# A change to a kernel

A Trainium2 kernel in raw Bass. Each change is traced through the code before it is run; then its result is given, and at the end why.

## The inputs

From the reference program:

~~~python
kernel_name = 'mk_seq_postln_d1_jaxref_r8_07f90b'
~~~

The reference program's inputs, by name, type and shape:

~~~text
L0_attn_x: float32 [16, 256, 128]
L0_attn_Wq: float32 [128, 128]
L0_attn_Wk: float32 [128, 128]
L0_attn_Wv: float32 [128, 128]
L0_attn_Wo: float32 [128, 128]
L0_attn_W_gamma: float32 [2, 64]
L0_attn_b_gamma: float32 [2, 64]
L0_attn_W_lambda: float32 [2, 64]
L0_attn_b_lambda: float32 [2, 64]
L0_ffn_w_gate: float32 [352, 128]
L0_ffn_w_up: float32 [352, 128]
L0_ffn_w_down: float32 [128, 352]
~~~

## The kernel

This version passes the check below. Parts that the changes do not touch are left out, as marked.

~~~python
from contextlib import ExitStack
import concourse.bass as bass
from concourse import mybir
ALU = mybir.AluOpType
ACT = mybir.ActivationFunctionType
AX = mybir.AxisListType
F32 = mybir.dt.float32
I32 = mybir.dt.int32
BF16 = mybir.dt.bfloat16
P = 128
BATCH, T, D = 16, 256, 128
H, DK = 2, 64
FF = 352
BLK = 16
TILES = BATCH * T // P
GT = 4
GW = GT * P
GROUPS = TILES // GT
SEQ = GW // T
PT = 2
PAIRS = TILES // PT
CH = [(0, P), (P, P), (2 * P, FF - 2 * P)]
FB = FF // BLK
DB = D // BLK
HW = PT * FF
NW = HW + PT * D
HB = HW // BLK
NB = NW // BLK
LN_EPS = 1e-5
NORM_MAX = 1e12
# ... lines 31 to 39 left out
MID = P // 2 - 1
MARKS = 2 * GT
# ... lines 42 to 45 left out
def postln_block(nc, xT_d, x_d, wqkv_d, wo_d, gates_d, wg_d, wu_d, wd_d, const_d, out_d):
    ctx = ExitStack()
    with ctx:
# ... lines 49 to 52 left out
        wqkv = sb("wqkv", [P, 3, P])
        wo = sb("wo", [P, P])
# ... lines 55 to 57 left out
        ident, head_ones, causal = consts[:, 0, :], consts[:, 1, :], consts[:, 2, :]
# ... lines 59 to 61 left out
        zero = sb("zero", [P, 1])
        half = sb("half", [P, GT])
        eps = sb("eps", [P, GT])
# ... lines 65 to 73 left out
        wdT = sb("wdT", [P, 3, P + 2])
        wd_sum = sb("wd_sum", [P, 3])
        xT = sb("xT", [P, GROUPS, GW])
        x = sb("x", [P, TILES, P])
        x1 = x
        q_sb = sb("q_sb", [P, 2, GW])
        v_sb = sb("v_sb", [P, 2, GW])
        k_sq = sb("k_sq", [P, GW])
        ss_log = sb("ss_log", [P, GW])
        k_rn = sb("k_rn", [P, GW])
        kn = sb("kn", [P, 2, GW])
        e_lam = sb("e_lam", [P, GW])
        e_gam = sb("e_gam", [P, GW])
        one_plus = sb("one_plus", [P, GW])
        inv_rho = sb("inv_rho", [P, GW])
        log_inv = sb("log_inv", [P, GW])
        rho = sb("rho", [P, GW])
        cum = sb("cum", [P, GW])
        cent = sb("cent", [P, GW])
        gap_tail = sb("gap_tail", [P, SEQ])
        gap = sb("gap", [P, SEQ])
        cum_max = sb("cum_max", [P, P])
        marks = sb("marks", [P, GROUPS * MARKS])
# ... lines 97 to 108 left out
        fall = sb("fall", [P, 2, GW])
        wr = sb("wr", [P, GW])
        u_sb = sb("u_sb", [P, 2, SEQ, 3, P])
        uT = sb("uT", [P, 2, SEQ, 3, P])
        a_sb = sb("a_sb", [P, 2, 2 * SEQ, 3, P])
        yT = sb("yT", [P, 2, GW])
        res = sb("res", [P, 2, GT, P])
        stats = sb("stats", [P, GT, 6])
        mv = sb("mv", [P, 2, GT, 2])
        var_eps = sb("var_eps", [P, 2, GT])
        rstd = sb("rstd", [P, 2, GT])
# ... lines 120 to 128 left out
        h_sum = sb("h_sum", [P, PT, FF])
# ... lines 130 to 134 left out
        silu = sb("silu", [P, 2, PT, FF])
        hqT = sb("hqT", [P, 2, PT, 3, P])
        res2 = sb("res2", [P, 2, PT, P + 2])
        squares = sb("squares", [P, PT, P])
        sum_sq = sb("sum_sq", [P, 2, PT])
        var_eps2 = sb("var_eps2", [P, PT])
        rstd2 = sb("rstd2", [P, 2, PT])
# ... lines 142 to 165 stand in the diff
            x_normed h_normed x_stepped h_stepped h_based x_summed h_summed x_rounded h_rounded x_quantised h_quantised h_turned h_copied down
            res2_done squared2 eps2_added rstd2_done shift2_done normed2
            stored_a stored_b
            marked spanned reached gate_reached judged counted far_known
            slow_x slow_proj slow_sq slow_ss slow_log slow_rn slow_kn slow_exp slow_plus slow_inv slow_rho
            slow_wr slow_zero slow_sel slow_rows slow_in slow_state slow_prod slow_sum slow_y slow_out
            slow_res slow_stat slow_agg slow_eps slow_pow slow_shift slow_x1""".split()
        S = {n: sem(n) for n in names}
        first_run = {}
        def after(eng, name, count):
            if isinstance(count, int) and count <= 0:
                return
            eng.wait_ge(S[name], count + first_run.get(name, 0))
        def cols(buf, p):
            return buf[:, p, :]
# ... lines 181 to 186 left out
        def over_tile_blocks(scales):
            n = scales.shape[-1] // PT
            return tiles(scales).unsqueeze(3).to_broadcast([P, PT, n, BLK])
        def over_blocks(scales):
            n = scales.shape[-1]
            return scales.unsqueeze(2).to_broadcast([P, n, BLK])
        def all_steps(eng, step, step2):
            for j in range(4):
                step(j, j % 2, j // 2)
            with eng.Fori(2, GROUPS // 2) as i:
                step(2 * i, 0, i)
                step(2 * i + 1, 1, i)
# ... lines 199 to 206 stand in the diff
        def ffn_steps(eng, step, first=0):
            for j in range(first, 8):
                step(j, j % 2, j // 2)
            with eng.Fori(4, PAIRS // 2) as i:
                step(2 * i, 0, i)
                step(2 * i + 1, 1, i)
            for j in range(PAIRS, PAIRS + 6):
                step(j, j % 2, j // 2)
        def live2(j, lag):
            return not isinstance(j, int) or lag <= j < PAIRS + lag
        def batch(j):
            return (0 if live2(j, 2) else HW), (NW if live2(j, 0) else HW)
        def second_run(eng, step):
# ... lines 220 to 239 left out
        def _(sp):
# ... lines 241 to 251 left out
            sp.dma_start(xT[:, 2:GROUPS, :].rearrange("p g t -> p (g t)"), xT_d[:, 2 * GW:]).then_inc(S["loaded_xr"], 16)
            sp.dma_start(wo[:, :], wo_d).then_inc(S["loaded_wo"], 16)
            sp.dma_start(x[:, :, :], x_d.rearrange("(t p) d -> p t d", p=P)).then_inc(S["loaded_xtok"], 16)
            def step(j, p, i):
                if not live2(j, 6):
                    return
                g = j - 6
                after(sp, "normed2", g + 1)
                dst = out_d[bass.ts(g, PT * P), :].rearrange("(t p) d -> p t d", p=P)
                sp.dma_start(dst, y_out[:, p]).then_inc(S[("stored_a", "stored_b")[p]], 16)
            ffn_steps(sp, step)
            sp.wait_ge(S["stored_a"], 8 * PAIRS)
            sp.wait_ge(S["stored_b"], 8 * PAIRS)
            with if_too_far(sp):
                sp.dma_start(x[:, :, :], x_d.rearrange("(t p) d -> p t d", p=P)).then_inc(S["slow_x"], 16)
                second_run(sp, step)
                sp.wait_ge(S["stored_a"], 16 * PAIRS)
                sp.wait_ge(S["stored_b"], 16 * PAIRS)
        @block.tensor
        def _(pe):
            pe.wait_ge(S["loaded_w"], 32)
            pe.wait_ge(S["loaded_c"], 16)
# ... lines 274 to 341 stand in the diff
                    pe.wait_ge(S["q_copied"], GROUPS)
                    for part in range(2):
                        for c, (_, rows) in enumerate(CH):
# ... lines 345 to 369 stand in the diff
                    after(pe, "x_quantised", g + 1)
                    after(pe, "x_copied", g)
                    after(pe, "h_copied", 2 * (g - 4) + 1)
                    for t in range(PT):
                        mm = pe.transpose(ps_xt[:, t * P:(t + 1) * P], b_q[:, q, HW + t * P:HW + (t + 1) * P], ident)
                    mm.then_inc(S["x_turned"], 1)
                def turn_h(t):
                    for c, (at, rows) in enumerate(CH):
                        mm = pe.transpose(ps_ht[0:rows, t, c * P:(c + 1) * P],
                                          b_q[:, p, t * FF + at:t * FF + at + rows], ident)
                    mm.then_inc(S["h_turned"], 1)
                def up(t):
                    return pe.matmul(ps_up[o][:, t, :], xqT[:, o, t, :], wuT[:, :], start=True, stop=True)
                if isinstance(j, int) and j == 1:
                    turn_x(0, 0)
                if live2(j, 1):
# ... lines 386 to 388 left out
                    for t in range(PT):
                        mm = pe.matmul(ps_g[:, t, :], xqT[:, o, t, :], wgT[:, :], start=True, stop=True)
                    mm.then_inc(S["gate_up"], 1)
# ... lines 392 to 410 left out
                if live2(j, 4):
                    g = j - 4
                    after(pe, "h_copied", 2 * (g + 1))
                    for t in range(PT):
# ... lines 415 to 417 left out
                        mm = pe.matmul(ps_dn[:, t, 0:P], ident,
# ... lines 419 to 422 left out
            with if_too_far(pe):
                pe.wait_ge(S["slow_x"], 16)
                with pe.Fori(0, GROUPS) as g:
# ... lines 426 to 429 left out
                    pe.matmul(ps[:, 2, :], wqkv[:, 2, :], rhs, start=True, stop=True).then_inc(S["slow_proj"], 1)
                    pe.wait_ge(S["slow_sq"], g + 1)
                    pe.matmul(ps[:, 3, :], head_ones, k_sq[:, :], start=True, stop=True).then_inc(S["slow_ss"], 1)
                    with pe.Fori(0, DK) as n:
                        pe.wait_ge(S["slow_sel"], g * DK + n + 1)
                        pe.wait_ge(S["slow_prod"], g * DK + n + 1)
                        pe.matmul(ps[:, 4, :], row_sel[:, :], v_sb[:, 0, :], start=True, stop=True)
                        pe.matmul(ps[:, 5, :], row_sel[:, :], q_sb[:, 0, :], start=True, stop=True).then_inc(S["slow_rows"], 1)
                    pe.wait_ge(S["slow_y"], g + 1)
                    for t in range(GT):
                        mm = pe.matmul(ps[:, 6, t * P:(t + 1) * P], yT[:, 0, t * P:(t + 1) * P], wo[:, :],
                                       start=True, stop=True, skip_group_check=True)
                    mm.then_inc(S["slow_out"], 1)
                pe.wait_ge(S["slow_x1"], GROUPS + 1)
                second_run(pe, step2)
        @block.scalar
        def _(act):
# ... lines 447 to 460 stand in the diff
                                         bias=gates[:, 1:2]).then_inc(S["lam_exp"], 1)
                    after(act, "inv_done", g)
                    nc.scalar.activation(e_gam[:, :], cols(kn, o), ACT.Exp, scale=neg_gates[:, 2:3],
# ... lines 464 to 524 stand in the diff
                    after(act, "x_turned", g + 1)
                    after(act, "gate_up", 2 * (g - 1))
                    nc.scalar.copy(xqT[:, q].rearrange("p t k -> p (t k)"), ps_xt).then_inc(S["x_copied"], 1)
                if isinstance(j, int) and j == 1:
                    copy_x(0, 0)
                if live2(j, 5):
# ... lines 531 to 533 left out
                    nc.scalar.copy(res2[:, o], ps_dn).then_inc(S["res2_done"], 1)
                if live2(j, 0):
                    after(act, "x_normed", j + 1)
                    after(act, "x_rounded", j)
                    nc.scalar.activation(x_step[:, :], x_norm[:, :], ACT.Square, scale=STEP_GAIN).then_inc(S["x_stepped"], 1)
# ... lines 539 to 543 left out
                if live2(j, 2):
# ... lines 545 to 550 left out
                    nc.scalar.activation(h_magic[:, :, :], h_step[:, :, :], ACT.Identity,
                                         bias=step_base[:, 0:1]).then_inc(S["h_based"], 1)
# ... lines 553 to 564 left out
                if live2(j, 5):
                    g = j - 5
                    after(act, "res2_done", g + 1)
                    for t in range(PT):
                        sq = nc.scalar.activation(squares[:, t, :], res2[:, o, t, 0:P], ACT.Square, scale=ROOT_P,
                                                  bias=res2[:, o, t, P + 1:P + 2], accum_out=sum_sq[:, o, t:t + 1])
                    sq.then_inc(S["squared2"], 1)
                if live2(j, 6):
# ... lines 573 to 575 left out
                    for t in range(PT):
                        last = nc.scalar.activation(y_out[:, p, t, :], res2[:, p, t, 0:P], ACT.Identity,
                                                    scale=rstd2[:, p, t:t + 1], bias=shift2[:, p, t:t + 1])
                    last.then_inc(S["normed2"], 1)
            all_steps(act, step, step2)
            with if_too_far(act):
                nc.scalar.preload_act_table_set("natural_log_exp_and_others")
                with act.Fori(0, GROUPS) as g:
# ... lines 584 to 591 left out
                    nc.scalar.activation(k_rn[:, :], ss_log[:, :], ACT.Exp, scale=-0.5,
                                         bias=norm_bias[:, 0:1]).then_inc(S["slow_rn"], 1)
                    act.wait_ge(S["slow_kn"], g + 1)
                    nc.scalar.activation(e_lam[:, :], kn[:, 0, :], ACT.Exp, scale=gates[:, 0:1], bias=gates[:, 1:2])
                    nc.scalar.activation(e_gam[:, :], kn[:, 0, :], ACT.Exp, scale=neg_gates[:, 2:3],
                                         bias=neg_gates[:, 3:4]).then_inc(S["slow_exp"], 1)
# ... lines 598 to 600 left out
        def _(dve):
# ... lines 602 to 633 left out
            def judge_reach():
                dve.wait_ge(S["marked"], GROUPS)
# ... lines 636 to 639 left out
                v.tensor_tensor(s3[:, :, 1], m3[:, :, 1], m3[:, :, 0], ALU.subtract).then_inc(S["spanned"], 1)
                v.tensor_reduce(reach[:, 1:2], m3[:, :, 1], AX.X, ALU.max).then_inc(S["reached"], 1)
                dve.wait_ge(S["spanned"], 1)
                v.tensor_reduce(reach[:, 0:1], spans[:, :], AX.X, ALU.max).then_inc(S["reached"], 1)
                s4 = spans[:, :].rearrange("p (s h) -> p s h", h=4)
                v.tensor_tensor(m4[:, :, 0], s4[:, :, 1], s4[:, :, 2], ALU.add).then_inc(S["spanned"], 1)
                dve.wait_ge(S["spanned"], 2)
                v.tensor_reduce(reach[:, 2:3], m4[:, :, 0], AX.X, ALU.max).then_inc(S["reached"], 1)
                v.tensor_tensor(abs_gates[:, :], gates[:, :], neg_gates[:, :], ALU.max).then_inc(S["gate_reached"], 1)
                dve.wait_ge(S["gate_reached"], 1)
                v.tensor_tensor(gate_reach[:, 0:1], abs_gates[:, 0:1], gates[:, 1:2], ALU.add)
                v.tensor_tensor(gate_reach[:, 1:2], abs_gates[:, 2:3], gates[:, 3:4], ALU.subtract).then_inc(S["gate_reached"], 1)
                dve.wait_ge(S["gate_reached"], 2)
                v.tensor_reduce(reach[:, 3:4], gate_reach[:, :], AX.X, ALU.max).then_inc(S["reached"], 1)
                dve.wait_ge(S["reached"], 4)
                v.tensor_tensor(reach[:, :], reach[:, :], reach_gain[:, :], ALU.mult).then_inc(S["reached"], 1)
                dve.wait_ge(S["reached"], 5)
# ... lines 657 to 682 stand in the diff
                    after(dve, "fall_done", g + 1)
# ... lines 684 to 715 stand in the diff
                        dve.wait_ge(S["loaded_xtok"], 16)
                    after(dve, "o_proj", g + 1)
# ... lines 718 to 760 stand in the diff
                        v.tensor_scalar(wdT[:, 0:2, at], wd_sum[:, 0:2], gain, None, ALU.mult)
                        mean = v.tensor_scalar(wdT[0:CH[2][1], 2, at:at + 1], wd_sum[0:CH[2][1], 2:3], gain, None,
                                               ALU.mult)
                    mean.then_inc(S["w_mean"], 1)
            def step2(j, p, i):
                o = p ^ 1
                if isinstance(j, int) and j < 6 and j % 2 == 0:
                    dve.wait_ge(S["x1_done"], j // 2 + 1)
                if isinstance(j, int) and j == 5:
                    dve.wait_ge(S["x1_done"], GROUPS)
                if live2(j, 2):
# ... lines 772 to 774 left out
                    v.tensor_tensor(ps_up[p], silu[:, p], ps_up[p], ALU.mult).then_inc(S["hidden"], 1)
# ... lines 776 to 832 left out
            with if_too_far(dve):
                v.memset(one_plus[:, :], 0.0).then_inc(S["slow_prod"], 1)
                with dve.Fori(0, GROUPS) as g:
# ... lines 836 to 850 left out
                    with dve.Fori(0, DK) as n:
# ... lines 852 to 854 left out
                        for s in range(SEQ):
                            seq = slice(s * T, (s + 1) * T)
# ... lines 857 to 862 left out
                        v.tensor_tensor(y_sum[:, :], y_sum[:, :], cent[:, :], ALU.add).then_inc(S["slow_sum"], 1)
                    dve.wait_ge(S["slow_sum"], (g + 1) * (DK + 1))
                    v.tensor_scalar(yT[:, 0, :], y_sum[:, :], -1.0, None, ALU.mult).then_inc(S["slow_y"], 1)
                    dve.wait_ge(S["slow_out"], g + 1)
                    v.tensor_tensor(res[:, 0].rearrange("p t d -> p (t d)"),
                                    x[:, bass.ts(g, GT), :].rearrange("p t d -> p (t d)"), ps[:, 6, :],
                                    ALU.add).then_inc(S["slow_res"], 1)
                    dve.wait_ge(S["slow_res"], g + 1)
                    for t in range(GT):
                        st = v.bn_stats(stats[:, t, :], res[:, 0, t, :])
                    st.then_inc(S["slow_stat"], 1)
                    dve.wait_ge(S["slow_stat"], g + 1)
                    v.memset(far[:, :], 0.0)
                    for t in range(GT):
                        st = v.bn_aggr(mv[:, 0, t, :], stats[:, t, :])
                    st.then_inc(S["slow_agg"], 1)
                    dve.wait_ge(S["slow_x1"], g + 2)
                dve.wait_ge(S["slow_x1"], GROUPS + 1)
                second_run(dve, step2)
        @block.gpsimd
        def _(pool):
            gp = nc.gpsimd
# ... lines 885 to 910 stand in the diff
                if isinstance(j, int) and j == 1:
                    pool.wait_ge(S["w_cc"], 1)
                    gp.tensor_tensor(wt_flat, wc_flat, w_flat, ALU.add).then_inc(S["w_sum"], 1)
                if isinstance(j, int) and j == 2:
                    pool.wait_ge(S["w_sum"], 1)
                    gp.tensor_tensor(w_flat, wt_flat, wc_flat, ALU.subtract).then_inc(S["w_rnd"], 1)
                if isinstance(j, int) and j == 3:
                    pool.wait_ge(S["w_rnd"], 1)
                    pool.wait_ge(S["w_sc"], 1)
                    gp.tensor_tensor(blocks(wq_flat), blocks(w_flat), over_blocks(w_scale[:, :]), ALU.mult).then_inc(S["w_qd"], 1)
            def step2(j, p, i):
                o = p ^ 1
                if live2(j, 3):
                    g = j - 3
                    after(pool, "h_summed", g + 1)
                    after(pool, "h_quantised", g)
                    gp.tensor_tensor(h_round[:, :], h_magic[:, :, :].rearrange("p t f -> p (t f)"),
                                     h_sum[:, :, :].rearrange("p t f -> p (t f)"), ALU.subtract).then_inc(S["h_rounded"], 1)
                    after(pool, "h_rounded", g + 1)
                    after(pool, "h_turned", 2 * (g - 1))
                    gp.tensor_tensor(blocks(b_q[:, o, 0:HW]), blocks(h_round[:, :]),
                                     over_blocks(block_scale[:, o, 0:HB]), ALU.mult).then_inc(S["h_quantised"], 1)
                if live2(j, 0):
                    after(pool, "x_rounded", j + 1)
                    after(pool, "x_turned", j - 1)
                    gp.tensor_tensor(blocks(b_q[:, p, HW:NW]), blocks(x_round[:, p]),
                                     over_blocks(block_scale[:, p, HB:NB]), ALU.mult).then_inc(S["x_quantised"], 1)
                if live2(j, 6):
                    g = j - 6
                    after(pool, "squared2", g + 1)
                    after(pool, "normed2", g - 1)
                    gp.tensor_tensor(var_eps2[:, :], sum_sq[:, p, :], eps[:, 0:PT], ALU.add).then_inc(S["eps2_added"], 1)
                    after(pool, "eps2_added", g + 1)
                    gp.tensor_tensor(rstd2[:, p, :], var_eps2[:, :], half[:, 0:PT], ALU.pow).then_inc(S["rstd2_done"], 1)
                    after(pool, "rstd2_done", g + 1)
                    gp.tensor_tensor(shift2[:, p, :], res2[:, p, :, P], rstd2[:, p, :],
                                     ALU.mult).then_inc(S["shift2_done"], 1)
# ... lines 948 to 1003 left out
~~~

## The check

Each version is built for the chip and then run in the instruction-level simulator with its race detector on. The run must end, and the outputs must be finite and agree with the reference within bounds. A version can fail by a data race, a semaphore race, a deadlock, NaN or inf, wrong values, a read of memory that it has not written, or a refusal by the build. The simulator fills memory that was never written with NaN and refuses most reads of bytes that still belong to an earlier tile.

## Change 1, to the kernel above

~~~diff
--- before.py
+++ after.py
@@ -142,24 +142,24 @@
         shift2 = sb("shift2", [P, 2, PT])
         y_out = sb("y_out", [P, 2, PT, P])
         ps = ctx.enter_context(nc.psum_tensor("ps", [P, 8, 512], F32))
-        ps_k, ps_q, ps_v = ps[:, 0, :], ps[:, 1, :], ps[:, 2, :]
+        ps_k, ps_q, ps_v = ps[:, 0, :], ps[:, 1, :], ps[:, 7, :]
         ps_ss = ps_q
-        ps_u = [ps[:, 3, 0:3 * P], ps[:, 4, 0:3 * P]]
-        ps_y = ps[:, 3, :]
-        ps_o = ps[:, 4, :]
-        ps_a = [ps[:, b, 0:3 * P] for b in (5, 6, 7, 2)]
+        ps_u = [ps[:, 2, 0:3 * P], ps[:, 3, 0:3 * P]]
+        ps_y = ps[:, 2, :]
+        ps_o = ps[:, 3, :]
+        ps_a = ps[:, 4:8, 0:3 * P]
         ps_g = ps[:, 0:2, 0:FF]
-        ps_up = [ps[:, 2:4, 0:FF], ps[:, 4:6, 0:FF]]
-        ps_max = [ps[:, b, FF:FF + NB] for b in (2, 4)]
-        ps_inv = [ps[:, b, FF + NB:FF + 2 * NB] for b in (2, 4)]
+        ps_up = [ps[:, 4:6, 0:FF], ps[:, 2:4, 0:FF]]
+        ps_max = [ps[:, b, FF:FF + NB] for b in (4, 2)]
+        ps_inv = [ps[:, b, FF + NB:FF + 2 * NB] for b in (4, 2)]
         ps_ht = ps[:, 6:8, 0:3 * P]
         ps_xt = ps[:, 6, 0:PT * P]
         ps_dn = ps[:, 7, 0:PT * (P + 2)].rearrange("p (t n) -> p t n", t=PT)
         names = """loaded_w loaded_wo loaded_c loaded_x0 loaded_x1 loaded_xr loaded_xtok loaded_ffn pads setup
-            k_proj q_proj v_proj k_summed scored u_turned y_summed o_proj
+            k_proj q_proj v_proj k_summed scored0 scored1 u_turned y_summed o_proj
             q_copied k_squared ss_logged k_rnormed lam_exp gam_exp inv_logged rho_done fall_done grow_done
-            anchored crossed u_copied
-            k_normed plus_one inv_done cum_done centred tailed gapped written u_grown u_moved v_copied masked y_done
+            anchored crossed0 crossed1 u_copied
+            k_normed plus_one inv_done cum_done centred tailed gapped written u_grown u_moved v_copied masked0 masked1 y_done
             res_done stat_done agg_done eps_added rstd_done shifted x1_done
             w_amax w_sc w_pd w_iv w_nrm w_ex w_cc w_sum w_rnd w_qd w_turned w_copied wd_summed w_mean
             x_turned x_copied gate_up siluted hidden amaxed scaled padded inverted
@@ -199,8 +199,9 @@
             step2(0, 0, 0)
             step(GROUPS, 0, GROUPS // 2)
             step(GROUPS + 1, 1, GROUPS // 2)
+            step(GROUPS + 2, 0, GROUPS // 2 + 1)
             step2(1, 1, 0)
-            step(GROUPS + 2, 0, GROUPS // 2 + 1)
+            step(GROUPS + 3, 1, GROUPS // 2 + 1)
             ffn_steps(eng, step2, 2)
         def live(j, lag):
             return not isinstance(j, int) or lag <= j < GROUPS + lag
@@ -274,68 +275,79 @@
             def scores(g, p, s):
                 after(pe, "v_copied", g + 1)
                 after(pe, "q_copied", g + 1)
+                after(pe, ("crossed0", "crossed1")[s], g)
                 for hd in range(H):
                     n, rows = H * s + hd, slice(DK * hd, DK * hd + DK)
-                    after(pe, "crossed", 4 * (g - 1) + n + 1)
-                    pe.matmul(ps_a[n][:, 0:2 * P], v_sb[rows, p, s * T:s * T + P],
+                    pe.matmul(ps_a[:, n, 0:2 * P], v_sb[rows, p, s * T:s * T + P],
                               q_sb[rows, p, s * T:(s + 1) * T], start=True, stop=True)
                 for hd in range(H):
                     n, rows = H * s + hd, slice(DK * hd, DK * hd + DK)
-                    pe.matmul(ps_a[n][:, 2 * P:3 * P], v_sb[rows, p, s * T + P:(s + 1) * T],
-                              q_sb[rows, p, s * T + P:(s + 1) * T], start=True, stop=True).then_inc(S["scored"], 1)
+                    mm = pe.matmul(ps_a[:, n, 2 * P:3 * P], v_sb[rows, p, s * T + P:(s + 1) * T],
+                                   q_sb[rows, p, s * T + P:(s + 1) * T], start=True, stop=True)
+                mm.then_inc(S[("scored0", "scored1")[s]], 1)
             def step(j, p, i):
                 o = p ^ 1
-                if live(j, 0):
-                    g = j
-                    if isinstance(j, int) and j < 3:
-                        pe.wait_ge(S[("loaded_x0", "loaded_x1", "loaded_xr")[j]], 16)
+                if live(j, 3):
+                    g = j - 3
+                    after(pe, "u_moved", g + 1)
+                    for s in range(SEQ):
+                        after(pe, ("y_done", "res_done")[s], g)
+                        for b in range(3):
+                            mm = pe.transpose(ps_u[s][:, b * P:(b + 1) * P], u_sb[:, o, s, b, :], ident)
+                        mm.then_inc(S["u_turned"], 1)
+                if live(j, 1):
+                    g = j - 1
                     rhs = xT[:, bass.ds(g, 1), :].rearrange("p g t -> p (g t)")
-                    after(pe, "k_normed", g)
-                    pe.matmul(ps_k, wqkv[:, 1, :], rhs, start=True, stop=True).then_inc(S["k_proj"], 1)
+                    after(pe, "ss_logged", g + 1)
+                    pe.matmul(ps_q, wqkv[:, 0, :], rhs, start=True, stop=True).then_inc(S["q_proj"], 1)
                 if live(j, 2):
                     g = j - 2
+                    scores(g, p, 0)
+                if live(j, 3):
+                    g = j - 3
                     after(pe, "u_copied", 2 * (g + 1))
-                    after(pe, "crossed", 4 * (g + 1))
+                    after(pe, "crossed0", g + 1)
+                    after(pe, "crossed1", g + 1)
                     for s in range(SEQ):
                         for hd in range(H):
                             rows = slice(DK * hd, DK * hd + DK)
                             n = H * s + hd
-                            pe.matmul(ps_y[rows, s * T:s * T + P], uT[:, p, s, 0, rows], a_sb[:, p, n, 0, :],
+                            pe.matmul(ps_y[rows, s * T:s * T + P], uT[:, o, s, 0, rows], a_sb[:, o, n, 0, :],
                                       start=True, stop=True, skip_group_check=True)
-                            pe.matmul(ps_y[rows, s * T + P:(s + 1) * T], uT[:, p, s, 1, rows], a_sb[:, p, n, 1, :],
+                            pe.matmul(ps_y[rows, s * T + P:(s + 1) * T], uT[:, o, s, 1, rows], a_sb[:, o, n, 1, :],
                                       start=True, stop=False, skip_group_check=True)
-                            mm = pe.matmul(ps_y[rows, s * T + P:(s + 1) * T], uT[:, p, s, 2, rows],
-                                           a_sb[:, p, n, 2, :], start=False, stop=True, skip_group_check=True)
+                            mm = pe.matmul(ps_y[rows, s * T + P:(s + 1) * T], uT[:, o, s, 2, rows],
+                                           a_sb[:, o, n, 2, :], start=False, stop=True, skip_group_check=True)
                     mm.then_inc(S["y_summed"], 1)
+                if live(j, 0):
+                    g = j
+                    if isinstance(j, int) and j < 3:
+                        pe.wait_ge(S[("loaded_x0", "loaded_x1", "loaded_xr")[g]], 16)
+                    rhs = xT[:, bass.ds(g, 1), :].rearrange("p g t -> p (g t)")
+                    after(pe, "k_normed", g)
+                    pe.matmul(ps_k, wqkv[:, 1, :], rhs, start=True, stop=True).then_inc(S["k_proj"], 1)
+                if live(j, 3):
+                    g = j - 3
+                    if isinstance(j, int) and j == 3:
+                        pe.wait_ge(S["loaded_wo"], 16)
+                    after(pe, "y_done", g + 1)
+                    for t in range(GT):
+                        mm = pe.matmul(ps_o[:, t * P:(t + 1) * P], yT[:, o, t * P:(t + 1) * P], wo[:, :],
+                                       start=True, stop=True, skip_group_check=True)
+                    mm.then_inc(S["o_proj"], 1)
                 if live(j, 1):
-                    scores(j - 1, o, 0)
+                    g = j - 1
+                    rhs = xT[:, bass.ds(g, 1), :].rearrange("p g t -> p (g t)")
+                    after(pe, "crossed1", g)
+                    pe.matmul(ps_v, wqkv[:, 2, :], rhs, start=True, stop=True).then_inc(S["v_proj"], 1)
                 if live(j, 0):
                     g = j
                     after(pe, "k_squared", g + 1)
                     after(pe, "q_copied", g)
                     pe.matmul(ps_ss, head_ones, k_sq[:, :], start=True, stop=True).then_inc(S["k_summed"], 1)
-                if live(j, 2):
-                    g = j - 2
-                    if isinstance(j, int) and j == 2:
-                        pe.wait_ge(S["loaded_wo"], 16)
-                    after(pe, "y_done", g + 1)
-                    for t in range(GT):
-                        mm = pe.matmul(ps_o[:, t * P:(t + 1) * P], yT[:, p, t * P:(t + 1) * P], wo[:, :],
-                                       start=True, stop=True, skip_group_check=True)
-                    mm.then_inc(S["o_proj"], 1)
                 if live(j, 1):
-                    scores(j - 1, o, 1)
-                if live(j, 0):
-                    g = j
-                    after(pe, "ss_logged", g + 1)
-                    pe.matmul(ps_q, wqkv[:, 0, :], rhs, start=True, stop=True).then_inc(S["q_proj"], 1)
-                if live(j, 1):
-                    after(pe, "u_moved", j)
-                    for s in range(SEQ):
-                        after(pe, ("y_done", "res_done")[s], j - 1)
-                        for b in range(3):
-                            mm = pe.transpose(ps_u[s][:, b * P:(b + 1) * P], u_sb[:, o, s, b, :], ident)
-                        mm.then_inc(S["u_turned"], 1)
+                    g = j - 1
+                    scores(g, o, 1)
                 if isinstance(j, int) and j == GROUPS:
                     pe.wait_ge(S["w_qd"], 1)
                     pe.wait_ge(S["k_normed"], GROUPS)
@@ -345,25 +357,22 @@
                             mm = pe.transpose(ps[:, part, c * P:c * P + rows], w_q[0:rows, 3 * part + c, :],
                                               ident[0:rows, 0:rows])
                     mm.then_inc(S["w_turned"], 1)
-                if live(j, 0):
-                    g = j
-                    after(pe, "crossed", 4 * g)
-                    pe.matmul(ps_v, wqkv[:, 2, :], rhs, start=True, stop=True).then_inc(S["v_proj"], 1)
-                if isinstance(j, int) and j == GROUPS:
-                    pe.wait_ge(S["crossed"], 4 * (GROUPS - 1) + 1)
+                if isinstance(j, int) and j == GROUPS + 1:
+                    pe.wait_ge(S["crossed1"], GROUPS)
                     wq_cols = w_q[:, :, :].rearrange("p c k -> p (c k)")
                     for c, (at, rows) in enumerate(CH):
-                        mm = pe.transpose(ps[0:rows, 5, c * P:(c + 1) * P],
+                        mm = pe.transpose(ps[0:rows, 7, c * P:(c + 1) * P],
                                           wq_cols[:, 6 * P + at:6 * P + at + rows], ident)
                     mm.then_inc(S["w_turned"], 1)
             def step2(j, p, i):
                 o = p ^ 1
                 if isinstance(j, int) and j == 1 and not first_run:
-                    pe.wait_ge(S["crossed"], 4 * GROUPS)
-                    pe.wait_ge(S["y_done"], GROUPS)
+                    pe.wait_ge(S["crossed0"], GROUPS)
+                    pe.wait_ge(S["crossed1"], GROUPS)
                     pe.wait_ge(S["w_copied"], 2)
                 if isinstance(j, int) and j == 2 and not first_run:
                     pe.wait_ge(S["res_done"], GROUPS)
+                    pe.wait_ge(S["y_done"], GROUPS)
                     pe.wait_ge(S["w_copied"], 3)
                     pe.wait_ge(S["w_mean"], 1)
                 def turn_x(g, q):
@@ -447,14 +456,35 @@
             nc.scalar.preload_act_table_set("natural_log_exp_and_others")
             act.wait_ge(S["loaded_w"], 32)
             act.wait_ge(S["setup"], 1)
-            def cross(g, p, units):
-                for n in units:
-                    after(act, "masked", 4 * g + n + 1)
-                    nc.scalar.copy(a_sb[:, p, n, 1, :], ps_a[n][:, P:2 * P]).then_inc(S["crossed"], 1)
+            def cross(g, p, s):
+                after(act, ("masked0", "masked1")[s], g + 1)
+                after(act, "y_summed", g - 1)
+                nc.scalar.copy(a_sb[:, p, H * s:H * s + H, 1, :],
+                               ps_a[:, H * s:H * s + H, P:2 * P]).then_inc(S[("crossed0", "crossed1")[s]], 1)
             def step(j, p, i):
                 o = p ^ 1
+                if live(j, 3):
+                    g = j - 3
+                    after(act, "y_done", g - 1)
+                    nc.scalar.activation(cols(fall, o), cent[:, :], ACT.Exp, scale=-1.0,
+                                         bias=zero[:, 0:1]).then_inc(S["fall_done"], 1)
+                    after(act, "y_summed", g - 1)
+                    for s in range(SEQ):
+                        after(act, "u_turned", 2 * g + s + 1)
+                        nc.scalar.copy(uT[:, o, s].rearrange("p b t -> p (b t)"), ps_u[s]).then_inc(S["u_copied"], 1)
+                if live(j, 2):
+                    g = j - 2
+                    after(act, "inv_logged", g + 1)
+                    after(act, "written", g)
+                    nc.scalar.activation(rho[:, :], log_inv[:, :], ACT.Exp, scale=-1.0,
+                                         bias=zero[:, 0:1]).then_inc(S["rho_done"], 1)
+                    cross(g, p, 1)
                 if live(j, 1):
                     g = j - 1
+                    after(act, "q_proj", g + 1)
+                    after(act, "scored0", g - 1)
+                    after(act, "scored1", g - 1)
+                    nc.scalar.copy(cols(q_sb, o), ps_q).then_inc(S["q_copied"], 1)
                     after(act, "k_normed", g + 1)
                     after(act, "plus_one", g)
                     nc.scalar.activation(e_lam[:, :], cols(kn, o), ACT.Exp, scale=gates[:, 0:1],
@@ -464,61 +494,44 @@
                                          bias=neg_gates[:, 3:4]).then_inc(S["gam_exp"], 1)
                 if live(j, 2):
                     g = j - 2
-                    after(act, "y_done", g - 1)
-                    nc.scalar.activation(cols(fall, p), cent[:, :], ACT.Exp, scale=-1.0,
-                                         bias=zero[:, 0:1]).then_inc(S["fall_done"], 1)
-                if live(j, 1):
-                    g = j - 1
-                    after(act, "q_proj", g + 1)
-                    after(act, "scored", 4 * (g - 1))
-                    nc.scalar.copy(cols(q_sb, o), ps_q).then_inc(S["q_copied"], 1)
-                if live(j, 1):
-                    g = j - 1
-                    after(act, "inv_done", g + 1)
-                    after(act, "cum_done", g)
-                    nc.scalar.activation(log_inv[:, :], inv_rho[:, :], ACT.Ln, bias=zero[:, 0:1]).then_inc(S["inv_logged"], 1)
-                if live(j, 0):
-                    after(act, "k_proj", j + 1)
-                    after(act, "k_summed", j)
-                    nc.scalar.activation(k_sq[:, :], ps_k, ACT.Square).then_inc(S["k_squared"], 1)
-                if live(j, 1):
-                    g = j - 1
-                    after(act, "inv_logged", g + 1)
-                    after(act, "written", g)
-                    nc.scalar.activation(rho[:, :], log_inv[:, :], ACT.Exp, scale=-1.0,
-                                         bias=zero[:, 0:1]).then_inc(S["rho_done"], 1)
                     after(act, "centred", g + 1)
                     after(act, "u_grown", g)
                     nc.scalar.activation(grow[:, :], cent[:, :], ACT.Exp, bias=zero[:, 0:1]).then_inc(S["grow_done"], 1)
                     after(act, "gapped", g + 1)
                     after(act, "u_moved", g)
                     nc.scalar.activation(anchor[:, :], gap[:, :], ACT.Exp, bias=zero[:, 0:1]).then_inc(S["anchored"], 1)
-                    after(act, "y_summed", g - 1)
-                    cross(g, o, (0, 1))
+                if live(j, 0):
+                    g = j
+                    after(act, "k_proj", g + 1)
+                    after(act, "k_summed", g)
+                    nc.scalar.activation(k_sq[:, :], ps_k, ACT.Square).then_inc(S["k_squared"], 1)
+                if live(j, 1):
+                    g = j - 1
+                    after(act, "inv_done", g + 1)
+                    after(act, "cum_done", g)
+                    nc.scalar.activation(log_inv[:, :], inv_rho[:, :], ACT.Ln, bias=zero[:, 0:1]).then_inc(S["inv_logged"], 1)
                 if live(j, 0):
                     g = j
                     after(act, "k_summed", g + 1)
                     nc.scalar.activation(ss_log[:, :], ps_ss, ACT.Ln, scale=LOG_GAIN,
                                          bias=log_floor[:, 0:1]).then_inc(S["ss_logged"], 1)
+                if live(j, 2):
+                    g = j - 2
+                    cross(g, p, 0)
+                if live(j, 0):
+                    g = j
                     after(act, "ss_logged", g + 1)
                     after(act, "k_normed", g)
                     nc.scalar.activation(k_rn[:, :], ss_log[:, :], ACT.Exp, scale=-0.5,
                                          bias=norm_bias[:, 0:1]).then_inc(S["k_rnormed"], 1)
-                if live(j, 1):
-                    cross(j - 1, o, (2, 3))
-                if live(j, 1):
-                    g = j - 1
-                    after(act, "y_summed", g - 1)
-                    for s in range(SEQ):
-                        after(act, "u_turned", 2 * g + s + 1)
-                        nc.scalar.copy(uT[:, o, s].rearrange("p b t -> p (b t)"), ps_u[s]).then_inc(S["u_copied"], 1)
                 if isinstance(j, int) and j == GROUPS:
                     act.wait_ge(S["w_turned"], 1)
                     nc.scalar.copy(wgT[:, :], ps[:, 0, 0:FF]).then_inc(S["w_copied"], 1)
                     nc.scalar.copy(wuT[:, :], ps[:, 1, 0:FF]).then_inc(S["w_copied"], 1)
+                if isinstance(j, int) and j == GROUPS + 1:
                     act.wait_ge(S["w_turned"], 2)
-                    nc.scalar.copy(wdT[:, 0:2, 0:P], ps[:, 5, 0:2 * P].rearrange("p (c n) -> p c n", c=2))
-                    nc.scalar.copy(wdT[0:CH[2][1], 2, 0:P], ps[0:CH[2][1], 5, 2 * P:3 * P]).then_inc(S["w_copied"], 1)
+                    nc.scalar.copy(wdT[:, 0:2, 0:P], ps[:, 7, 0:2 * P].rearrange("p (c n) -> p c n", c=2))
+                    nc.scalar.copy(wdT[0:CH[2][1], 2, 0:P], ps[0:CH[2][1], 7, 2 * P:3 * P]).then_inc(S["w_copied"], 1)
             def step2(j, p, i):
                 o = p ^ 1
                 def copy_x(g, q):
@@ -657,26 +670,73 @@
                 v.tensor_reduce(far[:, :], reach[:, :], AX.X, ALU.max).then_inc(S["reached"], 1)
                 dve.wait_ge(S["reached"], 6)
                 v.tensor_scalar(far[:, :], far[:, :], SPAN_MAX, None, ALU.is_gt).then_inc(S["judged"], 1)
-            def mask(g, p, units):
-                for n in units:
-                    after(dve, "scored", 4 * g + n + 1)
-                    pair = ps_a[n].rearrange("p (b t) -> p b t", b=3)[:, 0:3:2, :]
-                    v.tensor_tensor(a_sb[:, p, n, 0:3:2, :], pair, causal.unsqueeze(1).to_broadcast([P, 2, P]),
-                                    ALU.mult).then_inc(S["masked"], 1)
+            def mask(g, p, s):
+                after(dve, ("scored0", "scored1")[s], g + 1)
+                after(dve, "y_summed", g - 1)
+                pair = ps_a[:, H * s:H * s + H, :].rearrange("p n (b t) -> p n b t", b=3)[:, :, 0:3:2, :]
+                v.tensor_tensor(a_sb[:, p, H * s:H * s + H, 0:3:2, :], pair,
+                                causal.unsqueeze(1).unsqueeze(1).to_broadcast([P, H, 2, P]),
+                                ALU.mult).then_inc(S[("masked0", "masked1")[s]], 1)
             def step(j, p, i):
                 o = p ^ 1
+                if live(j, 3):
+                    g = j - 3
+                    after(dve, "res_done", g + 1)
+                    for t in range(GT):
+                        st = v.bn_stats(stats[:, t, :], res[:, o, t, :])
+                    st.then_inc(S["stat_done"], 1)
+                    after(dve, "stat_done", g + 1)
                 if live(j, 1):
                     g = j - 1
-                    after(dve, "lam_exp", g + 1)
-                    v.tensor_scalar(one_plus[:, :], e_lam[:, :], 1.0, None, ALU.add).then_inc(S["plus_one"], 1)
-                    after(dve, "plus_one", g + 1)
-                    after(dve, "gam_exp", g + 1)
-                    after(dve, "inv_logged", g)
-                    v.scalar_tensor_tensor(out=inv_rho[:, :], in0=e_gam[:, :], scalar=1.0, in1=one_plus[:, :],
-                                           op0=ALU.add, op1=ALU.mult).then_inc(S["inv_done"], 1)
-                    after(dve, "v_proj", g + 1)
-                    after(dve, "scored", 4 * (g - 1))
-                    v.tensor_copy(cols(v_sb, o), ps_v).then_inc(S["v_copied"], 1)
+                    after(dve, "marked", g)
+                    after(dve, "inv_logged", g + 1)
+                    for t in range(GT):
+                        tile = slice(t * P, (t + 1) * P)
+                        last = v.tensor_tensor_scan(cum[:, tile], log_inv[:, tile], cum_max[:, :], 0.0, ALU.add, ALU.min)
+                    last.then_inc(S["cum_done"], 1)
+                if live(j, 3):
+                    g = j - 3
+                    for t in range(GT):
+                        st = v.bn_aggr(mv[:, o, t, :], stats[:, t, :])
+                    st.then_inc(S["agg_done"], 1)
+                if live(j, 1):
+                    g = j - 1
+                    mask(g, o, 1)
+                if live(j, 0):
+                    g = j
+                    after(dve, "k_rnormed", g + 1)
+                    after(dve, "gam_exp", g - 1)
+                    after(dve, "lam_exp", g - 1)
+                    v.scalar_tensor_tensor(out=cols(kn, p), in0=k_rn[:, :], scalar=NORM_MAX, in1=ps_k,
+                                           op0=ALU.min, op1=ALU.mult).then_inc(S["k_normed"], 1)
+                if live(j, 1):
+                    g = j - 1
+                    after(dve, "cum_done", g + 1)
+                    after(dve, "fall_done", g)
+                    c3 = cum[:, :].rearrange("p (t k) -> p t k", k=P)
+                    x3 = cent[:, :].rearrange("p (t k) -> p t k", k=P)
+                    v.tensor_tensor(x3, c3, c3[:, :, MID:MID + 1].to_broadcast([P, GT, P]),
+                                    ALU.subtract).then_inc(S["centred"], 1)
+                if live(j, 4):
+                    g = j - 4
+                    after(dve, "rstd_done", g + 1)
+                    for t in range(GT):
+                        st = v.tensor_scalar(x1[:, bass.ds(GT * g + t, 1), :].rearrange("p t d -> p (t d)"), res[:, p, t, :],
+                                             mv[:, p, t, 0:1], rstd[:, p, t:t + 1], ALU.subtract, ALU.mult)
+                    st.then_inc(S["x1_done"], 1)
+                if live(j, 1):
+                    g = j - 1
+                    after(dve, "cum_done", g + 1)
+                    c3 = cum[:, :].rearrange("p (t k) -> p t k", k=P)
+                    v.tensor_tensor(gap_tail[:, :], c3[:, 0:GT:2, MID], c3[:, 0:GT:2, P - 1], ALU.subtract).then_inc(S["tailed"], 1)
+                    after(dve, "rho_done", g + 1)
+                    after(dve, "u_grown", g)
+                    v.scalar_tensor_tensor(out=wr[:, :], in0=rho[:, :], scalar=-1.0, in1=cols(kn, o),
+                                           op0=ALU.add, op1=ALU.mult).then_inc(S["written"], 1)
+                    after(dve, "tailed", g + 1)
+                    after(dve, "anchored", g)
+                    c3 = cum[:, :].rearrange("p (t k) -> p t k", k=P)
+                    v.tensor_tensor(gap[:, :], gap_tail[:, :], c3[:, 1:GT:2, MID], ALU.subtract).then_inc(S["gapped"], 1)
                 if live(j, 2):
                     g = j - 2
                     after(dve, "y_summed", g + 1)
@@ -684,32 +744,24 @@
                     after(dve, "o_proj", g - 1)
                     v.scalar_tensor_tensor(out=cols(yT, p), in0=ps_y, scalar=-1.0, in1=cols(fall, p),
                                            op0=ALU.mult, op1=ALU.mult).then_inc(S["y_done"], 1)
+                if live(j, 0):
+                    g = j
+                    after(dve, "lam_exp", g + 1)
+                    v.tensor_scalar(one_plus[:, :], e_lam[:, :], 1.0, None, ALU.add).then_inc(S["plus_one"], 1)
                 if live(j, 1):
                     g = j - 1
-                    after(dve, "inv_logged", g + 1)
-                    for t in range(GT):
-                        tile = slice(t * P, (t + 1) * P)
-                        last = v.tensor_tensor_scan(cum[:, tile], log_inv[:, tile], cum_max[:, :], 0.0,
-                                                    ALU.add, ALU.min)
-                    last.then_inc(S["cum_done"], 1)
                     after(dve, "cum_done", g + 1)
-                    c3 = cum[:, :].rearrange("p (t k) -> p t k", k=P)
-                    x3 = cent[:, :].rearrange("p (t k) -> p t k", k=P)
-                    after(dve, "fall_done", g)
-                    v.tensor_tensor(x3, c3, c3[:, :, MID:MID + 1].to_broadcast([P, GT, P]),
-                                    ALU.subtract).then_inc(S["centred"], 1)
-                    after(dve, "anchored", g)
-                    v.tensor_tensor(gap_tail[:, :], c3[:, 0:GT:2, MID], c3[:, 0:GT:2, P - 1],
-                                    ALU.subtract).then_inc(S["tailed"], 1)
-                    after(dve, "tailed", g + 1)
-                    v.tensor_tensor(gap[:, :], gap_tail[:, :], c3[:, 1:GT:2, MID], ALU.subtract).then_inc(S["gapped"], 1)
-                    after(dve, "rho_done", g + 1)
-                    after(dve, "u_grown", g)
-                    v.scalar_tensor_tensor(out=wr[:, :], in0=rho[:, :], scalar=-1.0, in1=cols(kn, o),
-                                           op0=ALU.add, op1=ALU.mult).then_inc(S["written"], 1)
+                    v.tensor_copy(marks[:, bass.ts(g, MARKS)], cum[:, MID:GW:P // 2]).then_inc(S["marked"], 1)
+                if live(j, 0):
+                    g = j
+                    after(dve, "plus_one", g + 1)
+                    after(dve, "gam_exp", g + 1)
+                    after(dve, "inv_logged", g)
+                    v.scalar_tensor_tensor(out=inv_rho[:, :], in0=e_gam[:, :], scalar=1.0, in1=one_plus[:, :],
+                                           op0=ALU.add, op1=ALU.mult).then_inc(S["inv_done"], 1)
                 if live(j, 1):
-                    after(dve, "y_summed", j - 2)
-                    mask(j - 1, o, (0, 1))
+                    g = j - 1
+                    mask(g, o, 0)
                 if live(j, 2):
                     g = j - 2
                     if isinstance(j, int) and j == 2:
@@ -718,43 +770,20 @@
                     v.tensor_tensor(res[:, p].rearrange("p t d -> p (t d)"),
                                     x[:, bass.ts(g, GT), :].rearrange("p t d -> p (t d)"), ps_o,
                                     ALU.add).then_inc(S["res_done"], 1)
-                if live(j, 1):
-                    mask(j - 1, o, (2, 3))
                 if live(j, 0):
                     g = j
-                    after(dve, "k_rnormed", g + 1)
-                    after(dve, "gam_exp", g - 1)
-                    after(dve, "lam_exp", g - 1)
-                    v.scalar_tensor_tensor(out=cols(kn, p), in0=k_rn[:, :], scalar=NORM_MAX, in1=ps_k,
-                                           op0=ALU.min, op1=ALU.mult).then_inc(S["k_normed"], 1)
-                if live(j, 2):
-                    g = j - 2
-                    after(dve, "res_done", g + 1)
-                    for t in range(GT):
-                        st = v.bn_stats(stats[:, t, :], res[:, p, t, :])
-                    st.then_inc(S["stat_done"], 1)
-                    after(dve, "stat_done", g + 1)
-                if live(j, 1):
-                    v.tensor_copy(marks[:, bass.ts(j - 1, MARKS)], cum[:, MID:GW:P // 2]).then_inc(S["marked"], 1)
-                if live(j, 2):
-                    for t in range(GT):
-                        st = v.bn_aggr(mv[:, p, t, :], stats[:, t, :])
-                    st.then_inc(S["agg_done"], 1)
-                if live(j, 3):
-                    g = j - 3
-                    after(dve, "rstd_done", g + 1)
-                    for t in range(GT):
-                        st = v.tensor_scalar(x1[:, bass.ds(GT * g + t, 1), :].rearrange("p t d -> p (t d)"), res[:, o, t, :],
-                                             mv[:, o, t, 0:1], rstd[:, o, t:t + 1], ALU.subtract, ALU.mult)
-                    st.then_inc(S["x1_done"], 1)
+                    after(dve, "v_proj", g + 1)
+                    after(dve, "scored0", g - 1)
+                    after(dve, "scored1", g - 1)
+                    v.tensor_copy(cols(v_sb, p), ps_v).then_inc(S["v_copied"], 1)
                 if isinstance(j, int) and j == 0:
                     weight_scales()
                 if isinstance(j, int) and j == 1:
                     weight_magic()
-                if isinstance(j, int) and j == GROUPS + 1:
+                if isinstance(j, int) and j == GROUPS + 2:
                     dve.wait_ge(S["w_turned"], 2)
-                    v.tensor_reduce(wd_sum[:, 0:2], ps[:, 5, 0:2 * P].rearrange("p (c n) -> p c n", c=2), AX.X, ALU.add)
-                    v.tensor_reduce(wd_sum[0:CH[2][1], 2:3], ps[0:CH[2][1], 5, 2 * P:3 * P], AX.X,
+                    v.tensor_reduce(wd_sum[:, 0:2], ps[:, 7, 0:2 * P].rearrange("p (c n) -> p c n", c=2), AX.X, ALU.add)
+                    v.tensor_reduce(wd_sum[0:CH[2][1], 2:3], ps[0:CH[2][1], 7, 2 * P:3 * P], AX.X,
                                     ALU.add).then_inc(S["wd_summed"], 1)
                     dve.wait_ge(S["wd_summed"], 1)
                     for at, gain in ((P, -1.0 / P), (P + 1, -ROOT_P / P)):
@@ -885,26 +914,26 @@
             pool.wait_ge(S["setup"], 1)
             def step(j, p, i):
                 o = p ^ 1
-                if live(j, 1):
-                    g = j - 1
+                if live(j, 2):
+                    g = j - 2
                     after(pool, "grow_done", g + 1)
                     after(pool, "written", g + 1)
                     after(pool, "u_turned", 2 * (g - 1))
                     for s in range(SEQ):
                         seq = slice(s * T, (s + 1) * T)
-                        last = gp.tensor_tensor(u_sb[:, o, s, 0:3:2, :], wr[:, seq].rearrange("p (b t) -> p b t", b=2),
+                        last = gp.tensor_tensor(u_sb[:, p, s, 0:3:2, :], wr[:, seq].rearrange("p (b t) -> p b t", b=2),
                                                 grow[:, seq].rearrange("p (b t) -> p b t", b=2), ALU.mult)
                     last.then_inc(S["u_grown"], 1)
                     after(pool, "u_grown", g + 1)
                     after(pool, "anchored", g + 1)
-                    gp.tensor_tensor(u_sb[:, o, :, 1, :], u_sb[:, o, :, 0, :],
+                    gp.tensor_tensor(u_sb[:, p, :, 1, :], u_sb[:, p, :, 0, :],
                                      anchor[:, :].unsqueeze(2).to_broadcast([P, SEQ, P]), ALU.mult).then_inc(S["u_moved"], 1)
-                if live(j, 2):
-                    g = j - 2
+                if live(j, 3):
+                    g = j - 3
                     after(pool, "agg_done", g + 1)
-                    gp.tensor_tensor(var_eps[:, p, :], mv[:, p, :, 1], eps[:, :], ALU.add).then_inc(S["eps_added"], 1)
+                    gp.tensor_tensor(var_eps[:, o, :], mv[:, o, :, 1], eps[:, :], ALU.add).then_inc(S["eps_added"], 1)
                     after(pool, "eps_added", g + 1)
-                    gp.tensor_tensor(rstd[:, p, :], var_eps[:, p, :], half[:, :], ALU.pow).then_inc(S["rstd_done"], 1)
+                    gp.tensor_tensor(rstd[:, o, :], var_eps[:, o, :], half[:, :], ALU.pow).then_inc(S["rstd_done"], 1)
                 if isinstance(j, int) and j == 0:
                     pool.wait_ge(S["w_iv"], 1)
                     gp.tensor_tensor(blocks(w_flat), blocks(w_flat), over_blocks(w_inv[:, :]), ALU.mult).then_inc(S["w_nrm"], 1)
~~~

### Trace

1. The diff, hunk by hunk.
 - PSUM map: ps_v moves to bank 7, ps_u to banks 2 and 3, ps_y to 2, ps_o to 3, ps_a to banks 4..7. ps_up, ps_max and ps_inv swap order and move to banks 4 and 2.
 - Names: scored, masked and crossed split into 0 and 1.
 - all_steps: step(GROUPS + 2) goes ahead of step2(1), and step(GROUPS + 3) is added.
 - PE step: reordered; transposes, y and o_proj take lag 3, q and v_proj lag 1, scores half 0 lag 2, half 1 lag 1. The wd transposes move to j == GROUPS + 1, bank 7. The step2 waits are adjusted.
 - ACT: cross copies two units at once; fall and uT copies take lag 3, rho, grow, anchor and cross lag 2.
 - DVE: mask takes two units; plus_one, inv_done and v_copied take lag 0; stats and aggregation lag 3, x1 lag 4. wd_sum moves to GROUPS + 2.
 - Pool: u_sb takes lag 2, rstd lag 3.

2. Sizes. TILES = 16*256/128 = 32, GROUPS = 32/4 = 8. all_steps gives step 0..3, a loop over i = 2, 3 (steps 4..7), then step2(0), step 8, 9, 10, step2(1), step 11, then step2 from 2. Lag 4 on DVE ends at j = 11 with g = 7, so the added step is the one needed for the last x1.

3. Banks. v_proj(g) writes bank 7, also used by unit 3. It waits "crossed1" >= g, so all earlier groups have left the bank; scores(g, o, 1) then waits "v_copied" >= g+1. Transposes for g into bank 2 wait "y_done" >= g, and into bank 3 "res_done" >= g; ps_y(g) waits both u copies. ps_q and ps_ss in bank 1 alternate through ss_logged and q_copied. These reuses are ordered.

4. Operands. mask reads [P, 2, 2, 128] from PSUM with one SBUF broadcast input: three free dims, one PSUM input. The Trainium skill allows at most one PSUM tensor input on VectorE, and this has one. cross reads [P, 2, 128] over two banks; each is one instruction on one engine after "masked". The destination a_sb has two parities, and both mask and cross wait "y_summed" >= g-1, which releases group g-2. No conflict there.

5. One increment for two heads: `mm.then_inc(S[("scored0", "scored1")[s]], 1)` sits on the last of four matmuls. The Trainium skill states that matmuls complete in program order, so the last covers the earlier ones. The heads use different row groups but different banks. Closed.

6. Alignment of the engines' step numbers. DVE step j now holds:
 - centred, g = j-1, waiting `after(dve, "fall_done", g)`, i.e. fall_done >= j-1;
 - written, g = j-1, waiting rho_done >= j;
 - y_done, g = j-2, waiting y_summed >= j-1;
 - plus_one, g = j, waiting lam_exp >= j+1;
 - v_copied, g = j, waiting v_proj >= j+1.
 ACT step j makes fall for g = j-3 (fall_done = j-2), rho for j-2 (rho_done = j-1) and lam_exp = j. PE step j makes y_summed = j-2 and v_proj = j. So every one of these DVE waits is met only by ACT or PE step j+1. Is that a cycle by itself?

7. Start. DVE step 0: k_normed 1 needs k_rnormed 1 from ACT step 0, present. plus_one waits lam_exp >= 1, from ACT step 1: q_proj 1 (PE step 1, ss_logged 1), k_normed 1; met. v_copied waits v_proj >= 1, PE step 1; met, because PE's P-step 1 q_proj and k_proj precede it and need only k_normed 1. No cycle.

8. Middle trip, ACT and PE step 6 against DVE step 5. ACT fall g = 3 gives fall_done 4, which DVE centred g = 4 needs. PE transposes g = 3 need u_moved 4 from Pool step 5, which needs grow_done 4 from ACT step 5, centred 4 from DVE step 4. ACT rho_done 5 then releases DVE written 5. PE y_summed 4 needs crossed0 4 (ACT step 5) and crossed1 4; DVE y_done 4 follows, then o_proj 4. ACT lam_exp 6 needs k_normed 6, done earlier in DVE step 5; v_proj 6 needs crossed1 5, from masked1 5 in DVE step 5. The skewed pipeline turns as long as ACT may enter step j+1 while DVE is inside step j.

9. Does that hold at the seam, where something stands between step 7 and step 8? In ACT's stream, `all_steps(act, step, step2)` places step2(0, 0, 0) there. Its live2(j, 0) part reads `after(act, "x_normed", j + 1)`, so ACT waits x_normed >= 1 before step 8.

10. Who increments x_normed? No printed ACT, PE, SP or Pool line does. The producing lines lie in the omitted DVE part of step2 or elsewhere. Pool's step2(0) waits "x_rounded" >= 1, which is downstream of x_stepped and so of x_normed, before its omitted tail, so a Pool producer there could not run first either. The DVE step2 prologue waits `dve.wait_ge(S["x1_done"], j // 2 + 1)` for the input of pair 0, which places the normalising of x in DVE step2(0). By all_steps that comes after DVE step 7.

11. DVE step 7 by numbers. The scan needs inv_logged 7 (ACT step 7: inv_done 7 from DVE step 6), met. mask(6, o, 1) needs scored1 7 from PE step 7, met. k_normed 8 needs k_rnormed 8 from ACT step 7, met. centred with g = 6 waits fall_done >= 6. ACT steps 3..7 run fall for g = 0..4, giving fall_done = 5. The sixth comes from step 8, g = 5.

12. So DVE step 7 stops at fall_done 5 < 6; ACT is in step2(0) at x_normed 0 < 1; ACT step 8 is behind that wait, and DVE step2(0) is behind step 7. Even past this point, rho_done >= 7 and lam_exp >= 8 in DVE step 7 also need ACT step 8. In the code before the change fall had lag 2, so ACT step 7 gave fall_done 6 and the seam was open. Moving step(GROUPS + 2) does not touch this seam.

13. Remaining places. The wd transposes into bank 7 wait crossed1 8; ps_up[0] in banks 4..5 waits both crossed semaphores, and ps_up[1] in 2..3 waits res_done and y_done 8. The bank exchange suits the order. The new semaphores each have one incrementing engine. No earlier fault was found.

14. Weighing: the cycle ACT step2(0) -> x_normed -> DVE step2(0) -> DVE step 7 -> fall_done 6 -> ACT step 8 is met on every schedule, before any output is stored. Only the unprinted x_normed line leaves doubt. The forecast is a deadlock.

Verdict before the run: it deadlocks (chance of passing: 6 in 100).

### Result

The version deadlocked.

~~~text
DeadlockException: Deadlock detected!
simulate(): machine quiescent with 9 timeline(s) still parked — deadlock:
  Core 0: ACT waits for DVE, DVE waits for ACT.
  The program has branches, so an instruction said to be still to come may never run.
  Core 0: ACT is stuck at I-1505 (Activation, kernel.py:551): x_normed (Sem177) is 0 and must be >= 1. DVE I-2710 (TensorTensor, kernel.py:849) would add 1, but comes 33 instructions after I-2619, where DVE is stuck; 19 more instructions would add to it.
  Core 0: DVE is stuck at I-2619 (TensorTensor, kernel.py:718): fall_done (Sem127) is 5 and must be >= 6. ACT I-1507 (Activation, kernel.py:469) would add 1, but comes 1 instruction after I-1505, where ACT is stuck; 2 more instructions would add to it.
  Core 0: PE is stuck at I-435 (EventSemaphore, just before kernel.py:315): u_copied (Sem132) is 10 and must be >= 12. ACT I-1510 (TensorCopy, kernel.py:474) would add 1, but comes 3 instructions after I-1505, where ACT is stuck; 5 more instructions would add to it.
  Core 0: SP is stuck at I-67 (DMACopy, kernel.py:262): normed2 (Sem196) is 0 and must be >= 1. ACT I-1682 (Activation, kernel.py:590) would add 1, but comes 112 instructions after I-1505, where ACT is stuck; 19 more instructions would add to it.
  Core 0: PL is stuck at I-3574 (TensorTensor, kernel.py:965): x_rounded (S
~~~

## Trying a fix

Step 12 found it: ACT parks at x_normed 0 < 1, DVE at fall_done 5 < 6. DVE steps 7, 8 and 9 also need ACT or PE steps 8, 9 and 10, so step2(0) must follow step(GROUPS + 2); one place later would only move the cycle.

~~~diff
--- before.py
+++ after.py
@@ -197,8 +197,8 @@
                 step(2 * i, 0, i)
                 step(2 * i + 1, 1, i)
-            step2(0, 0, 0)
             step(GROUPS, 0, GROUPS // 2)
             step(GROUPS + 1, 1, GROUPS // 2)
             step(GROUPS + 2, 0, GROUPS // 2 + 1)
+            step2(0, 0, 0)
             step2(1, 1, 0)
             step(GROUPS + 3, 1, GROUPS // 2 + 1)
~~~

ACT and PE now finish step 10 before step2(0), giving fall_done 8, y_summed 8 and o_proj 8, all that DVE needs through step 9. DVE step 10 needs only Pool step 9 and w_turned 2. Step 11 still precedes step2(5), which needs x1_done 8. Delaying step2(0) adds no earlier bank reuse. The left-out step2 lines and races that the deadlock hid are the remaining risk. Chance of passing: 82 in 100.

The patched version passed the check.

The run confirms that moving `step2(0, 0, 0)` behind `step(GROUPS + 2, 0, GROUPS // 2 + 1)` cures the deadlock; the patched version was not run on a chip. It gives up the placing of step2(0) ahead of steps 8 to 10, and keeps the new lags and banks. The forecast's "needs only Pool step 9 and w_turned 2" holds for the work of the other engines; DVE step 10 also waits `res_done` 8, `stat_done` 8 and `wd_summed` 1, all from DVE itself. Its list "all that DVE needs through step 9" is too short: DVE also needs, for example, `lam_exp` 8 and `v_proj` 8 in step 7 and `rho_done` 8 in step 8. ACT and PE steps 8 and 9 give these, so the place chosen for step2(0) still holds.

## Why change 1 failed

Each engine takes its stream in order, so a wait must not depend on work queued behind it; this rule comes from the code. Before the change, the ACT and PE work that DVE needed ahead of the inserted step also stood ahead of it in their streams. A chip would be harmed too (not run): the Trainium skill's page on debugging hangs names an unsatisfiable set of semaphore waits as a cause of a kernel-level hang.

The trace in hindsight. The forecast was right. Steps 11 and 12 decided it. Step 7 is false where it says `q_proj` and `k_proj` "need only k_normed 1": `q_proj` waits `ss_logged` >= 1, and `k_proj` in step 1 also waits `loaded_x1` >= 16. Neither depends on a later DVE step, so its conclusion stands. Step 10 rested on left-out lines: it inferred from the `x1_done` wait that DVE increments `x_normed`. The message settles this by naming a DVE instruction as the one that would add 1.

To carry over. When a change shifts some engines by one step of a software pipeline, recount the waits at each place where another phase's step is inserted, and look for an engine that needs an increment queued behind that inserted step on the engine it waits for. It is a deadlock when the inserted step in turn waits, directly or through other engines, for work queued behind the first engine's wait.
